# A change to a kernel

A Trainium2 kernel in Tile. Each change is traced through the code before it is run; then its result is given, and at the end why.

## The inputs

The reference program's inputs, by name, type and shape:

~~~text
x: float32 [2, 2048, 512]
ctx_1024: float32 [2, 77, 512]
mask_BxS2_ff1: float32 [2, 77]
g_xattn: float32 [2]
g_ffn: float32 [2]
L0_xattn_Wq: float32 [512, 512]
L0_xattn_bq: float32 [512]
L0_xattn_Wk: float32 [512, 512]
L0_xattn_bk: float32 [512]
L0_xattn_Wv: float32 [512, 512]
L0_xattn_bv: float32 [512]
L0_xattn_Wo: float32 [512, 512]
L0_xattn_bo: float32 [512]
L0_ffn_rhs: float32 [512, 512]
L1_xattn_Wq: float32 [1024, 512]
L1_xattn_Wk: float32 [1024, 512]
L1_xattn_Wv: float32 [1024, 512]
L1_xattn_Wo: float32 [512, 1024]
L1_xattn_bo: float32 [512]
L1_ffn_prototypes: float32 [32, 512]
L1_ffn_B: float32 [32, 16, 512]
L1_ffn_A: float32 [32, 512, 16]
L1_ffn_bias: float32 [32, 512]
L1_ffn_temp: float32 []
~~~

## The kernel

This version passes the check below. Parts that the changes do not touch are left out, as marked.

~~~python
import math
from contextlib import ExitStack
import numpy as np
import concourse.bacc as bacc
import concourse.bass as bass
import concourse.tile as tile
from concourse import bass_isa, bass_utils, mybir
from concourse._compat import with_exitstack
F16 = mybir.dt.float16
F32 = mybir.dt.float32
I32 = mybir.dt.int32
AF = mybir.ActivationFunctionType
ALU = mybir.AluOpType
AX = mybir.AxisListType
PSUM = bass.MemoryType.PSUM
DRAM = bass.MemoryType.DRAM
P = 128
D = 512
NB = 2
T = 2048
S = 77
H = 16
FL = H * S
NBLK = 10
FLP = NBLK * P
LO = FLP - P
MID = LO + FLP - FL
NT = NB * T // P
TPB = T // P
NE = 32
EPS = 1e-5
MAGIC = 12582912.0
LN15 = 15.0 * math.log(2.0)
BIG = 32768.0
G1 = [(0, 6), (6, 12), (12, 16)]
def blk_heads(b):
    lo = b * P
    hi = min(lo + P, FL) - 1
    return lo // S, hi // S + 1
def blk_rows(b):
    return min(P, FL - b * P)
class Clock:
    HOP = 0.0
    slack, infl = 0.0, 1.0
    SAME = {"PE": 0.0, "DVE": 0.127, "ACT": 0.143, "POOL": 0.096, "DMA": 0.0}
    OTHER = {"PE": 0.2, "DVE": 0.15, "ACT": 0.15, "POOL": 0.09, "DMA": 0.0}
    def __init__(self):
        self.free = {e: [[0.0, 1e9]] for e in ("PE", "DVE", "ACT", "POOL", "PORT")}
        self.acc, self.end, self.prog, self.warm, self.floor, self.dmas = {}, 0.0, [], 3.4, 0.0, []
        self.ops, self.last, self.log = [], [], []
    @staticmethod
    def span(ap):
        d = list(ap.ap)
        size = 2 if ap.dtype == F16 else 4
        off, p0, p1 = ap.offset, 0, 1
        if ap.space != DRAM:
            row, n = d.pop(0)
            p0, off = divmod(off, row)
            p1 = p0 + n
        return ap.tensor.name, off * size, (off + sum((n - 1) * s for s, n in d) + 1) * size, p0, p1
    def busy(self, t):
        return max([a[4] for q in self.acc.get(t.tensor.name, ()) for a in q], default=0.0)
    def when(self, ap):
        n, lo, hi, p0, p1 = self.span(ap)
        return max([a[4] for q in self.acc.get(n, ()) for a in q if lo < a[1] and hi > a[0]], default=0.0)
# ... lines 66 to 79 left out
    def spans(self, me, reads, writes):
        rd, wr = [self.span(v) for v in reads], [self.span(v) for v in writes]
        return rd, [(wr[0][0], 0, 2048, 0, P)] if me == "PE" else wr
    def probe(self, stages, reads, writes):
        eng, cost, port = stages[0]
        t = self.ready(eng, *self.spans(eng, reads, writes))
        return self.fit(self.free, eng, t, cost, port)[1] + cost
# ... lines 87 to 100 left out
    def seek(gaps, t, cost):
        i = len(gaps) - 1
        while i and gaps[i - 1][1] >= t + cost:
            i -= 1
        while max(gaps[i][0], t) + cost > gaps[i][1]:
            i += 1
        return i, max(gaps[i][0], t)
    def fit(self, free, me, t, cost, port):
        while True:
            i, f = self.seek(free[me], t, cost)
            if not port:
                return [(me, i)], f
            j, g = self.seek(free["PORT"], f, cost)
            if g <= f:
                return [(me, i), ("PORT", j)], f
            t = g
    @staticmethod
    def take(gaps, i, first, cost):
        s, e = gaps[i]
        gaps[i : i + 1] = [g for g in ([s, first], [first + cost, e]) if g[1] - g[0] > 0.03]
# ... lines 121 to 167 left out
    def refine(self, rounds):
# ... lines 169 to 171 left out
        for i, (_, deps) in enumerate(self.ops):
# ... lines 173 to 177 left out
        for _ in range(rounds):
            order = sorted(range(n), key=lambda i: (-last[i], -i))
            _, me = self.place(order, succ, True)
            order = sorted(range(n), key=lambda i: (-me[i], i))
            start, last = self.place(order, pred, False)
            best = min(best, (max(last), start, list(self.sel)))
            self.log.append(max(last))
        return best
    def add(self, fn, stages, reads, writes, order, alts=None):
        alts = [([(e, c * (1.0 if e == "PE" else self.infl), g) for e, c, g in s], late, f)
                for s, late, f in alts or [(stages, 0.0, fn)]]
        stages = alts[0][0]
# ... lines 190 to 195 left out
        else:
            eng, cost, port = stages[0]
            gaps = self.free[eng]
            if eng == "PE":
                s = gaps[-1][0]
                if t > s + 2.0:
# ... lines 202 to 211 left out
        for sp, w in [(s, False) for s in rd] + [(s, True) for s in wr]:
            q = self.acc.setdefault(sp[0], ([], []))
            if w:
                for k in range(2):
                    q[k][:] = [a for a in q[k] if not (sp[1] <= a[0] and a[1] <= sp[2] and sp[3] <= a[2] and a[3] <= sp[4])]
            q[0 if w else 1].append((*sp[1:], t, me, i))
        self.ops.append((alts, deps))
        self.last.append(t)
        self.end = max(self.end, t)
        self.prog.append((first, len(self.prog), fn, order, stages[0][:2]))
def _cols(ap):
    n = 1
    for s in ap.shape[1:]:
        n *= s
    return n
class Engine:
    def __init__(self, e, name, clock):
        self.e, self.name, self.clock = e, name, clock
    def __getattr__(self, op):
        f = getattr(self.e, op)
        def call(*a, **k):
            outs, ins = self.parts(a, k)
            self.clock.add(lambda: f(*a, **k), self.stages(op, outs, ins, ALU.pow in a), ins, outs, self.name)
        return call
    @staticmethod
    def parts(a, k):
        aps = [v for v in a if hasattr(v, "tensor")]
        kws = {n: v for n, v in k.items() if hasattr(v, "tensor")}
        outs = [kws.pop(n) for n in ("out", "accum_out") if n in kws]
        if "out" not in k and aps:
            outs.insert(0, aps.pop(0))
        return outs, aps + list(kws.values())
    def stages(self, op, outs, ins, power=False):
        o = outs[0]
        n = _cols(o)
        if "dma" in op:
            tr = "transpose" in op
            b = n * o.shape[0] * (2 if o.dtype == F16 else 4)
            return [("HWDGE", 0.62 if tr else 0.45, 0.65),
                    ("DMA", 0.875e-3 * n if tr else b / 360e3, 0.95 + self.clock.slack)]
        nm = self.name
        if nm == "PE":
            half = ins[0].dtype == F32 and ins[1].shape[0] == 64
            return [(nm, max((2 if half else 4 if ins[0].dtype == F32 else 1) * n * 0.4167e-3 + 0.0037, 0.027), 0.0)]
        ni = max([n] + [_cols(v) for v in ins])
        ptr = sum(1 for v in ins[1:] if _cols(v) == 1)
        ps = any(v.space == PSUM for v in ins)
        if nm == "ACT":
            return [(nm, 0.095 + ni * 0.833e-3 + 0.093 * (ptr + (len(outs) > 1)) - 0.045 * ps, 0.0)]
        inner = [v for v in ins if v.space != PSUM and _cols(v) > 1]
        if nm == "DVE":
            c, two = 1.04e-3, o.space != PSUM and not ps and n > 1
            fast = op in ("tensor_copy", "tensor_scalar")
            if fast and two:
                c = 0.52e-3
            if op == "memset":
                c = 0.52e-3 if o.dtype == F16 else 1.04e-3
            if op == "reciprocal":
                c = 6.25e-3
            port = (fast and two) or (op in ("tensor_tensor", "scalar_tensor_tensor") and len(inner) > 1)
            return [(nm, 0.08 + ni * c + 0.06 * ptr + 0.05 * ps, float(port))]
        if op == "partition_all_reduce":
            return [(nm, 0.6 + ni * 6.3e-3, 1.0)]
        bc = any(s == 0 for v in ins for s, _ in list(v.ap)[1:])
        c = (1.66e-3 if bc else 1.9e-3 if o.dtype == F16 else 2.08e-3) if op == "tensor_tensor" else (0.39e-3 if o.dtype == F16 else 0.86e-3) if op == "memset" else 0.9e-3
        b = 0.46 + 0.17 * n if power else 0.26
        return [(nm, b + ni * c, float(op != "memset"))]
def first_of(choices, *a):
    alts = []
    for e, op, late in choices:
        outs, ins = e.parts(a, {})
        st = e.stages(op, outs, ins)
        alts.append((st, late, lambda f=getattr(e.e, op): f(*a)))
    c = e.clock
    best = min(range(len(alts)), key=lambda i: c.probe(alts[i][0], ins, outs) + alts[i][1] * alts[i][0][0][1])
    st, late, fn = alts.pop(best)
    alts.insert(0, (st, late, fn))
    c.add(fn, st, ins, outs, choices[best][0].name, alts)
@with_exitstack
def flamingo(ctx: ExitStack, tc: tile.TileContext, I, out):
    nc = tc.nc
    opt = dict(first=(11, 10, 3, 4, 3),carve=('uuuu', 'utt'),bufs=(11, 11, 4, 5, 4, 2),pol=(9, 0, 0.2, 0, -0.5),pr=(10, 0, 5, 5, 0, 0, 0, 0),keep=5,bias=(1,0.6,1),win=-1,bonus=(0, 0, 0, -2),load='wk0 wv0 wk1_0 wq0 wk1_1 wo0 rhs wv1_1 wq1_1 wq1_0 wv1_0 wo1_0 wo1_1 At Bt',l1=1,res=(0, 1),ref=2,lat=(.05,.1,1),whole=(6,1,1,0,0))
    opt.update(I.get("_opt", {}))
    ck = Clock()
    ck.HOP, ck.slack, ck.infl = opt.get("lat", (0.18, 0.0, 1.0))
    V, SC, G, PE, SY = (Engine(e, n, ck) for e, n in (
        (nc.vector, "DVE"), (nc.scalar, "ACT"), (nc.gpsimd, "POOL"), (nc.tensor, "PE"), (nc.sync, "SP")))
    bias_ = opt.get("bias", (0.0, 0.0, 0.0))
    def tt(*a):
        first_of(((V, "tensor_tensor", bias_[0]), (G, "tensor_tensor", 0.0)), *a)
    def cpy(*a):
        first_of(((V, "tensor_copy", bias_[1]), (SC, "copy", 0.0)), *a)
    def zero(t):
        first_of(((V, "memset", bias_[2]), (G, "memset", 0.0)), t, 0.0)
    cp = ctx.enter_context(tc.tile_pool(name="cp", bufs=1))
    pp = ctx.enter_context(tc.tile_pool(name="pp", bufs=1))
    dr = ctx.enter_context(tc.tile_pool(name="dr", bufs=1, space=DRAM))
    psp = ctx.enter_context(tc.tile_pool(name="psp", bufs=1, space=PSUM))
    banks = [psp.tile([P, 512], F32, tag=f"bank{i}", name=f"bank{i}") for i in range(8)]
    dvb = banks.pop()
    def ct(name, shape, dt=F32):
        return cp.tile(shape, dt, tag=name, name=name)
    def mm(but=None):
        t = min((b for b in banks if b is not but), key=ck.busy)
        banks.remove(t)
        banks.append(t)
        return t
    slots = {}
    def slot_pool(tag, shape, dt, n):
        slots[tag] = {"free": [], "shape": shape, "dt": dt, "left": n, "n": 0}
    def acq(tag, keep=0):
        r = slots[tag]
        while r["left"] + len(r["free"]) <= keep:
            yield False
        if r["left"]:
            r["left"] -= 1
            r["n"] += 1
            t = cp.tile(r["shape"], r["dt"], tag=f"{tag}_{r['n']}", name=f"{tag}_{r['n']}")
            if tag == "pp":
                V.memset(t[:, FL:], 0.0)
            return t
        t = min(r["free"], key=ck.when)
        r["free"] = [q for q in r["free"] if q is not t]
        return t
    def rel(tag, t):
        slots[tag]["free"].append(t)
    def carve(t, tags):
        flat = t.rearrange("p a n -> p (a n)")
        o = 0
        for g in tags:
            g = {"u": "u", "E": "E", "p": "pp", "t": "pt"}[g]
            n = {"u": D, "E": FL, "pp": FLP // 2, "pt": FLP // 2}[g]
            v = flat[:, o : o + n]
            o += n
            if g == "pp":
                v = f16v(v)
                V.memset(v[:, FL:], 0.0)
            elif g == "pt":
                v = f16v(v).rearrange("p (a n) -> p a n", n=P)
            rel(g, v)
    def until(*names):
        while not all(sw.get(n) for n in names):
            yield False
    def f16v(t):
        return t.bitcast(F16)
    nx, nu, ne, npp, npt, nw = opt.get("bufs", (10, 17, 4, 4, 6, 4))
    n1 = opt.get("first", (10, 8, 4, 2, 2))
    for tag, shape, dt, n in (("x", [P, D], F32, n1[0]), ("u", [P, D], F32, n1[1]), ("E", [P, FL], F32, n1[2]),
                              ("pp", [P, FLP], F16, n1[3]), ("pt", [P, NBLK, P], F16, n1[4]),
                              ("W", [P, 4, D], F32, nw)):
        slot_pool(tag, shape, dt, n)
    def split(h, l, src, scale):
        SC.activation(h, src, AF.Copy, scale=scale)
        V.scalar_tensor_tensor(l, src, scale, h, ALU.mult, ALU.subtract)
    sw = {"l1": 0}
    done = {"x": 0, "L0": 0, "L1": 0}
# ... lines 368 to 378 left out
    ipad = pp.tile([P, 320], F16, tag="ipad", name="ipad")
# ... lines 380 to 382 left out
    eye = pp.tile([P, P], F32, tag="eye", name="eye")
    V.tensor_copy(eye, ipad[:, 96:224])
    ctxT = pp.tile([P, 4, NB, S], F32, tag="ctxT", name="ctxT")
# ... lines 386 to 389 left out
    row = pp.tile([P, D + NB * S + 5], F32, tag="row", name="row")
    mk = row[:, D : D + NB * S].rearrange("p (b s) -> p b s", b=NB)
    gv = row[:, D + NB * S : D + NB * S + 4]
    tmpb = row[:, D + NB * S + 4 :]
    def absmax(c0, src):
        n = len(src.shape) - 1
        V.tensor_reduce(mx[: src.shape[0], c0 : c0 + 1], src, (AX.X, AX.XY, AX.XYZ)[n - 1],
                        ALU.max, apply_absolute_value=True)
    def norm2(c0, src, junk=None):
        n = _cols(src)
        j = None
        if junk is None:
            j = yield from acq("E")
            junk = f16v(j)
        jv = junk[: src.shape[0], :n]
        if len(src.shape) == 3:
            jv = jv.rearrange("p (a b) -> p a b", a=src.shape[1])
        c = mx[: src.shape[0], c0 : c0 + 1]
        SC.activation(jv, src, AF.Square, accum_out=c)
        G.tensor_tensor(c, c, phalf[: src.shape[0], :1], ALU.pow)
        if j is not None:
            rel("E", j)
        yield True
    def gmax(name, c0, c1):
        k = c1 - c0
        am = ct(name, [P, k])
        ps = mm()
        PE.transpose(ps[:, :P], mx[:, c0 : c0 + P], eye)
        V.tensor_reduce(cb[:k, :1], ps[:k, :P], AX.X, ALU.max)
        V.tensor_copy(cb[:k, 1:], cb[:k, :1].broadcast_to([k, P - 1]))
        ps = mm()
        PE.transpose(ps[:, :k], cb[:k, :], eye[:k, :k])
        V.tensor_scalar(am, ps[:, :k], 1e-15, None, ALU.max)
        return am
    def pow2_of(name, am):
        k = am.shape[-1]
        e = ct(name + "_e", [P, k])
        V.tensor_scalar(e.bitcast(I32), am.bitcast(I32), 0x7F800000, None, ALU.bitwise_and)
        s = ct(name + "_s", [P, k])
        V.reciprocal(s, e)
        V.tensor_scalar(s, s, 8192.0, None, ALU.mult)
        return s
    def bound(name, am, add=None):
        t = ct(name, [P, 1])
        V.tensor_tensor(t, am[:, 1:2], am[:, 2:3], ALU.max)
        V.tensor_scalar(t, t, am[:, 0:1], 64.0, ALU.mult, ALU.mult)
        if add is not None:
            V.tensor_tensor(t, t, add, ALU.add)
        V.tensor_scalar(t, t, 1e-15, None, ALU.max)
        return pow2_of(name + "2", t)
    W = {}
    A = ct("A", [P, 4, 2, FL], F16)
    U = ct("U", [P, NBLK, 2, D], F16)
    BB = ct("BB", [P, 4, 2, D], F16)
    AA = ct("AA", [P, 4, 2, D], F16)
    Bh, Bl, Ah, Al = BB[:, :, 0], BB[:, :, 1], AA[:, :, 0], AA[:, :, 1]
    def w32(t):
        return t.bitcast(F32).rearrange("p (k n) -> p k n", k=4)
# ... lines 448 to 465 left out
            def at(k):
                q = slots[k]
                return 0.0 if q["left"] else min([ck.when(t) for t in q["free"]], default=1e9)
# ... lines 469 to 481 left out
    def early_over():
        while not sw.get("late") or len(slots["Wu"]["free"]) < 2:
            yield False
    def wget(n):
        while n not in W:
            yield False
        return W[n]
    def wrel(n):
        rel(wtag[n], W.pop(n))
    def proj(wt, evac):
        for m2 in range(2):
            ps = mm()
            for m in range(2):
                mo = 2 * m2 + m
                o = ps[:, m * NB * S : (m + 1) * NB * S]
                for k in range(4):
                    PE.matmul(o, wt[:, k, mo * P : (mo + 1) * P], ctxT[:, k].rearrange("p b s -> p (b s)"),
                              start=(k == 0), stop=(k == 3))
            evac(m2, ps)
            yield True
    def evac_bias(dst, bias):
        def f(m2, ps):
            for m in range(2):
                mo = 2 * m2 + m
                SC.activation(dst[:, mo, :], ps[:, m * NB * S : (m + 1) * NB * S], AF.Identity,
                              bias=bias[:, mo : mo + 1])
        return f
# ... lines 509 to 514 left out
    c0 = ct("c0", [P, 1])
    c1 = ct("c1", [P, 1])
    kf = pp.tile([P, 4, NB * S], F32, tag="kf", name="kf")
    vf = pp.tile([P, 4, NB * S], F32, tag="vf", name="vf")
    kst1_d = dr.tile([P, H, S], F16, tag="kst_d", name="kst_d")
    kb_d = dr.tile([2, H, S], F16, tag="kb_d", name="kb_d")
    v01_d = dr.tile([P, 2 * NBLK * 96], F16, tag="v0_d", name="v0_d")
    A1_d = dr.tile([P, 8, FL], F16, tag="A_d", name="A_d")
    U1_d = dr.tile([4, 2, P, FLP], F16, tag="U_d", name="U_d")
    S_ = {}
# ... lines 525 to 542 left out
        ps2 = mm(), mm()
        bl = f16v(t)[:4, 8 * S + FL : 16 * S + FL].rearrange("p (a g s) -> p a g s", a=2, g=4)
        for g2, ps in enumerate(ps2):
# ... lines 546 to 559 left out
    def prepK():
        w = yield from wget("wk0")
        yield from proj(w, evac_bias(kf, bk))
        wrel("wk0")
        absmax(0, kf)
        yield True
        S_["K"] = pow2_of("sK", gmax("amK", 0, 1))
        yield from until("row")
        V.tensor_scalar(sKb, anyv, S_["K"], None, ALU.mult)
        sw["kf"] = True
        yield from build_k(0, kst)
        sw["k"] = True
# ... lines 572 to 621 left out
                    V.scalar_tensor_tensor(vbd[r, :, c], src, S_["V"][r, :], vbd[r, :, c],
                                           ALU.mult, ALU.subtract)
# ... lines 624 to 661 left out
    def prep0b():
        yield from build_k(1, kst1_d)
        vs = yield from acq("E")
        v01 = f16v(vs)[:, : 2 * NBLK * 96].rearrange("p (a k n) -> p a k n", a=2, k=NBLK)
        yield from build_v(1, v01)
        SY.dma_start(out=v01_d, in_=f16v(vs)[:, : 2 * NBLK * 96])
        rel("E", vs)
        sw["0b"] = True
        yield True
    rsb = ct("rsb", [P, D])
    rq = ct("rq", [P, 4, D], F16)
    def prepR():
        rhs = yield from wget("rhs")
        rmx = yield from acq("u")
        V.tensor_reduce(rmx, rhs.rearrange("p k n -> p n k"), AX.X, ALU.max, apply_absolute_value=True)
        yield True
        ps = mm()
        for k in range(4):
            PE.transpose(ps[:, k * P : (k + 1) * P], rmx[:, k * P : (k + 1) * P], eye)
        sc = ct("rsc", [P, 2, 4])
        V.tensor_reduce(sc[:, 0], ps.rearrange("p (k n) -> p k n", k=4), AX.X, ALU.max)
        V.tensor_scalar(sc[:, 0], sc[:, 0], 1e-12, 1.0 / 127.0, ALU.max, ALU.mult)
        V.reciprocal(sc[:, 1], sc[:, 0])
        yield True
        for i, dst in enumerate((rsb, rmx)):
            w = yield from acq("u")
            cpy(w.rearrange("p (k n) -> p k n", k=4), sc[:, i].unsqueeze(2).broadcast_to([P, 4, P]))
            ps = mm()
            for k in range(4):
                PE.transpose(ps[:, k * P : (k + 1) * P], w[:, k * P : (k + 1) * P], eye)
            cpy(dst, ps)
            rel("u", w)
            yield True
        for k in range(4):
            tt(rhs[:, k], rhs[:, k], rmx, ALU.mult)
            SC.activation(rhs[:, k], rhs[:, k], AF.Identity, bias=magic)
            V.tensor_scalar(rhs[:, k], rhs[:, k], MAGIC, -127.0, ALU.subtract, ALU.max)
            V.tensor_scalar(rq[:, k], rhs[:, k], 127.0, None, ALU.min)
            yield True
        wrel("rhs")
        rel("u", rmx)
        sw["R"] = True
    c3 = ct("c3", [P, 1])
    c4 = ct("c4", [P, 1])
    def compact(name):
        return pp.tile([P, NB, 8, S], F32, tag=name, name=name)
    def evac_heads(kc, i):
        def f(m2, ps):
            mo = 4 * i + 2 * m2
            cpy(kc[:, :, mo : mo + 2, :], ps[:, : 4 * S].rearrange("p (m b s) -> p b m s", m=2, b=2))
        return f
    def fold(wof, kc, b, prs, ms):
        a = mm()
        ps2 = a, mm(a)
        o = 0
        for m in ms:
            for pr in prs:
                for r in range(2):
                    rs = slice(64 * r, 64 * r + 64)
                    PE.matmul(ps2[r][:, o : o + S], wof(pr)[rs, m * P : (m + 1) * P], kc[rs, b, pr, :],
                              start=True, stop=True)
                o += S
        return [ps[:, :o] for ps in ps2]
    def head2(t, pr0, n, r):
        return t[:, 2 * pr0 * S : 2 * (pr0 + n) * S].rearrange("p (m r s) -> p m r s", m=n, r=2)[:, :, r, :]
    def prepA():
        yield from wget("wk1_0")
        kc = compact("k1")
        for i in range(2):
            w = yield from wget(f"wk1_{i}")
            yield from proj(w, evac_heads(kc, i))
            wrel(f"wk1_{i}")
        yield from norm2(4, kc.rearrange("p b m s -> p (b m s)"), A[:, 0].rearrange("p a n -> p (a n)"))
        yield True
        wq1 = []
        for i in range(2):
            w = yield from wget(f"wq1_{i}")
            yield from norm2(5 + i, w, A[:, 1 + i].rearrange("p a n -> p (a n)"))
            wq1.append(w)
            yield True
        sA = bound("sA", gmax("am2", 4, 7))
        S_["A"], S_["k1"] = sA, kc
        V.reciprocal(c3, sA)
        V.tensor_scalar(c3, c3, 2.0 ** -14, None, ALU.mult)
        yield True
        for i in range(2):
            for ki in range(4):
                ps2 = fold(lambda pr: wq1[pr // 4][:, pr % 4, :], kc, 0, range(4 * i, 4 * i + 4), (ki,))
                for r, ps in enumerate(ps2):
                    split(head2(A[:, ki, 0], 4 * i, 4, r), head2(A[:, ki, 1], 4 * i, 4, r),
                          ps.rearrange("p (m s) -> p m s", s=S), sA)
                yield True
# ... lines 754 to 756 left out
    def prepU():
        yield from wget("wv1_0")
        kc = compact("v1")
        for i in range(2):
            w = yield from wget(f"wv1_{i}")
            yield from proj(w, evac_heads(kc, i))
            wrel(f"wv1_{i}")
        yield from norm2(8, kc.rearrange("p b m s -> p (b m s)"))
        absmax(11, bo1)
        yield True
        wo1 = []
        for i in range(2):
            w = yield from wget(f"wo1_{i}")
            yield from norm2(9 + i, w)
            wo1.append(w)
            yield True
        am3 = gmax("am3", 8, 12)
        sU = bound("sU", am3, am3[:, 3:4])
        S_["U"], S_["v1"] = sU, kc
        V.reciprocal(c4, sU)
        V.tensor_scalar(c4, c4, tg[:, 1:2], 2.0 ** -15, ALU.mult, ALU.mult)
        yield True
        yield from early_over()
        for m in range(4):
            hl = []
            for a in range(2):
                t = yield from acq("pp", 1 - a)
                hl.append(t)
            for i in range(2):
                ps2 = fold(lambda pr: wo1[pr // 4][:, pr % 4, :], kc, 0, range(4 * i, 4 * i + 4), (m,))
                if i == 0:
                    V.tensor_scalar(ps2[0][:, :S], ps2[0][:, :S], bo1[:, m : m + 1], None, ALU.add)
                for r, ps in enumerate(ps2):
                    split(head2(hl[0], 4 * i, 4, r), head2(hl[1], 4 * i, 4, r),
                          ps.rearrange("p (m s) -> p m s", s=S), sU)
                yield True
            cpy(hl[0][:, FL:], hl[0][:, LO:MID])
            cpy(hl[1][:, FL : 2 * FL - MID], hl[0][:, MID:FL])
            for a in range(2):
                SY.dma_start_transpose(U[:, :, a, m * P : (m + 1) * P], hl[a])
                rel("pp", hl[a])
            yield True
        wrel("wo1_0")
        wrel("wo1_1")
        sw["U"] = True
    def prep1b():
        for src, kc, sc, bias in ((I["wq1"], S_["k1"], S_["A"], None), (I["wo1T"], S_["v1"], S_["U"], bo1)):
            for pr in range(8):
                w = yield from acq("u")
                SY.dma_start(out=w, in_=src[pr * P : (pr + 1) * P, :])
                yield True
                c2 = slice(2 * pr * S, 2 * (pr + 1) * S)
                st = yield from acq("pp")
                sv = st[:, :FL].rearrange("p (m a n) -> p m a n", m=4, a=2)
                ps2 = fold(lambda _: w, kc, 1, (pr,), range(4))
                if bias is not None and pr == 0:
                    for m in range(4):
                        o = ps2[0][:, m * S : (m + 1) * S]
                        V.tensor_scalar(o, o, bias[:, m : m + 1], None, ALU.add)
                for r, ps in enumerate(ps2):
                    rs = slice(r * S, (r + 1) * S)
                    split(sv[:, :, 0, rs], sv[:, :, 1, rs], ps.rearrange("p (m s) -> p m s", s=S), sc)
                yield True
                rel("u", w)
                d = A1_d[:, :, c2] if bias is None else U1_d[:, :, :, c2].rearrange("m a p n -> p (m a) n")
                SY.dma_start(out=d, in_=sv.rearrange("p m a n -> p (m a) n"))
                if bias is not None and pr == 7:
                    c = FL - 2 * S
                    for a, t0, s0, s1 in ((0, FL, LO, MID), (1, FL, MID, FL), (1, 2 * FL - MID, MID, MID + FLP + MID - 2 * FL)):
                        SY.dma_start(out=U1_d[:, a, :, t0 : t0 + s1 - s0].rearrange("m p n -> p m n"),
                                     in_=sv[:, :, 0, s0 - c : s1 - c])
                rel("pp", st)
                yield True
        sw["1b"] = True
    mph = ct("mph", [P, 4, NE], F16)
    mpl = ct("mpl", [P, 4, NE], F16)
    bst = ct("bst", [96, D], F16)
    np2 = ct("np2", [P, NE])
    c5 = ct("c5", [P, 1])
    c6 = ct("c6", [P, 1])
    c7 = ct("c7", [P, 1])
    rt = ct("rt", [P, 1])
    wts = []
    def prepM():
        ms = yield from acq("u")
        mp = ms[:, : 4 * NE].rearrange("p (k n) -> p k n", k=4)
        SY.dma_start(out=mp, in_=I["protoT"].rearrange("(k p) n -> p k n", p=P))
        bu = yield from acq("u")
        bs = bu[:96, :]
        for i in range(3):
            SY.dma_start(out=bs[32 * i : 32 * i + 32, :], in_=I["mbias"])
        ones = pp.tile([P, P], F32, tag="ones", name="ones")
        V.memset(ones, 1.0)
        for i in range(3):
            w = ct(f"wt{i}", [P, P], F16)
            V.memset(w[:, 96:], 0.0)
            t = ct(f"top{i}", [P, 8])
            V.memset(t, 1.0)
            wts.append((w, t, ct(f"wT{i}", [P, P], F16), dvb[:, 204 + 96 * i : 300 + 96 * i]))
        yield from until("rowd")
        V.tensor_scalar(rt, tmpb, -1.0, None, ALU.mult)
        V.tensor_tensor(rt, rt, tmpb, ALU.max)
        V.tensor_scalar(rt, rt, 0.1, None, ALU.max)
        V.reciprocal(rt, rt)
        Bw = yield from wget("Bt")
        yield from norm2(12, Bw)
        yield True
        Aw = yield from wget("At")
        yield from norm2(13, Aw)
        yield True
# ... lines 867 to 870 left out
        V.tensor_scalar(c7, c7, s4[:, 3:4], 2.0 ** 23, ALU.mult, ALU.mult)
        V.tensor_scalar(s4[:, 1:2], s4[:, 1:2], c7, None, ALU.min)
        V.tensor_scalar(s4[:, 3:4], s4[:, 0:1], s4[:, 1:2], 2.0 ** -23, ALU.mult, ALU.mult)
        yield True
        for w, h, l, c in ((Bw, Bh, Bl, 0), (Aw, Ah, Al, 1)):
            for k in range(4):
                t = yield from acq("u")
                G.tensor_tensor(t, w[:, k], s4[:, c : c + 1].broadcast_to([P, D]), ALU.mult)
                cpy(h[:, k], t)
                tt(l[:, k], t, h[:, k], ALU.subtract)
                rel("u", t)
                yield True
        split(mph, mpl, mp, s4[:, 2:3])
        SC.activation(bst, bs, AF.Copy, scale=s4[:96, 3:4])
        V.scalar_tensor_tensor(bst[64:96, :], bs[64:96, :], s4[64:96, 3:4], bst[64:96, :],
                               ALU.mult, ALU.subtract)
        V.tensor_tensor(mp, mp, mp, ALU.mult)
        ps = mm()
        for k in range(4):
            PE.matmul(ps[:, :NE], ones, mp[:, k, :], start=(k == 0), stop=(k == 3))
        V.tensor_scalar(np2, ps[:, :NE], -1.0, None, ALU.mult)
        V.reciprocal(c5, s4[:, 2:3])
# ... lines 893 to 896 left out
        yield True
        rel("u", ms)
        rel("u", bu)
        sw["M"] = True
    x_t, small, ph = {}, {}, {}
    def sml(c, lo, hi):
        n = x_t[c].tensor.name
        if n not in small:
            small[n] = cp.tile([P, 128], F32, tag=f"s_{n}", name=f"s_{n}")
        return small[n][:, lo:hi]
    where_ = {}
    def pst(c, lo, hi):
        n = x_t[c].tensor.name
        i = where_.setdefault(n, len(where_))
        assert i < 12
        return dvb[:, 17 * i + lo : 17 * i + hi]
    def ln(c):
# ... lines 914 to 919 left out
        rr = sml(c, 8, 9)
        G.tensor_scalar(rr, mv[:, 1:2], EPS, 2.0 ** -22, ALU.add, ALU.mult)
        G.tensor_tensor(rr, rr, mhalf[:, :1], ALU.pow)
        yield True
        m = pst(c, 16, 17)
        V.tensor_scalar(m, mv[:, 0:1], rr, -1.0, ALU.mult, ALU.mult)
        V.scalar_tensor_tensor(xn, xt, rr, m.broadcast_to([P, D]), ALU.mult, ALU.add)
        yield True
        return xn
    def hl_T(xn):
        hl = yield from acq("u")
        h = f16v(hl)
        SC.copy(h[:, :D], xn)
        tt(h[:, D : 2 * D], xn, h[:, :D], ALU.subtract)
        rel("u", xn)
        yield True
        xT = yield from acq("u")
        v = f16v(xT).rearrange("p (a n) -> p a n", n=P)
        SY.dma_start_transpose(v, h)
        rel("u", hl)
        yield True
        return xT, v
    def probs_T(E, pack):
        ph = yield from acq("pp", 1 if sw.get("U") else opt.get("res", (0, 1))[1])
        SC.copy(ph[:, :FL], E)
        if pack:
            tt(ph[:, FL:], E[:, LO:MID], ph[:, LO:MID], ALU.subtract)
        yield True
        PTh = yield from acq("pt", 1)
        SY.dma_start_transpose(PTh, ph)
        pl = yield from acq("pp")
        if pack:
            tt(pl[:, :LO], E[:, :LO], ph[:, :LO], ALU.subtract)
            SC.copy(pl[:, LO:FL], ph[:, LO:FL])
            tt(pl[:, FL : 2 * FL - MID], E[:, MID:], ph[:, MID:FL], ALU.subtract)
        else:
            tt(pl[:, :FL], E, ph[:, :FL], ALU.subtract)
        rel("pp", ph)
        rel("E", E)
        yield True
        PTl = yield from acq("pt")
        SY.dma_start_transpose(PTl, pl)
        rel("pp", pl)
        yield True
        return PTh, PTl
    def softmax(E3, o, h0, h1, raw, nm, su, scale, shift):
        o3 = o.rearrange("p (h s) -> p h s", s=S)
        V.tensor_reduce(raw[:, h0:h1], o3, AX.X, ALU.max, negate=True)
        V.tensor_scalar(nm[:, h0:h1], raw[:, h0:h1], scale, shift, ALU.mult, ALU.add)
        for h in range(h0, h1):
            SC.activation(E3[:, h, :], o3[:, h - h0, :], AF.Exp, bias=nm[:, h : h + 1],
                          scale=scale, accum_out=su[:, h : h + 1])
    def mm12(ps, xv, wh, wl, stop=True):
        n = 0
        for x0, w_ in ((0, wh), (0, wl), (4, wh)):
            for k in range(4):
                PE.matmul(ps, xv[:, x0 + k, :], w_(k), start=(n == 0), stop=stop and n == 11)
                n += 1
    def L0(c):
        xt = x_t[c]
        xn = yield from ln(c)
        xT, xv = yield from hl_T(xn)
        yield from until("q", "row")
        tt(xt, xt, gb0, ALU.add)
        qs = []
        for i in range(2):
            t = yield from acq("u")
            qs.append(t)
        ps = mm()
        mm12(ps, xv, lambda k: wq0h[:, k, :], lambda k: wq0l[:, k, :])
        rel("u", xT)
        for i in range(2):
            q = f16v(qs[i]).rearrange("p (h n) -> p h n", n=P)
            G.memset(q[:, :, 96:], BIG)
            src = ps[:, 256 * i : 256 * i + 256].rearrange("p (h d) -> p h d", d=32)
            SC.activation(q[:, :, :64].rearrange("p h (r d) -> p h r d", r=2),
                          src.unsqueeze(2).broadcast_to([P, 8, 2, 32]), AF.Copy, scale=2.0 ** -20)
            V.scalar_tensor_tensor(q[:, :, 64:96], src, 2.0 ** -20, q[:, :, :32], ALU.mult, ALU.subtract)
        yield True
        qv = []
        for i in range(2):
            t = yield from acq("u")
            qv.append((t, f16v(t).rearrange("p (h n) -> p h n", n=P)))
            SY.dma_start_transpose(qv[i][1], f16v(qs[i]))
            rel("u", qs[i])
        yield True
        if c == TPB:
            while done["L0"] < TPB or not sw.get("0b"):
                yield False
            SY.dma_start(out=kst, in_=kst1_d)
            SY.dma_start(out=v0.rearrange("p a k n -> p (a k n)"), in_=v01_d)
            sw["L0"] = True
        while c > TPB and not sw.get("L0"):
            yield False
        yield from until("k")
        E = yield from acq("E", 0 if sw.get("U") else opt.get("res", (0, 0))[0])
        E3 = E.rearrange("p (h s) -> p h s", s=S)
        raw, nm, su = pst(c, 0, 16), sml(c, 32, 48), sml(c, 48, 64)
        for h0, h1 in G1:
            ps = mm()
            for h in range(h0, h1):
                PE.matmul(ps[:, (h - h0) * S : (h - h0 + 1) * S], qv[h // 8][1][:, h % 8, :], kst[:, h, :],
                          start=True, stop=True)
            softmax(E3, ps[:, : (h1 - h0) * S], h0, h1, raw, nm, su, c0, LN15)
            if h1 == H:
                for t, _ in qv:
                    rel("u", t)
            yield True
        V.reciprocal(su, su)
        PTh, PTl = yield from probs_T(E, False)
        yield from until("v")
        on = yield from acq("u")
        ps = mm()
        n = 0
        for p_, v_ in ((PTh, 0), (PTh, 1), (PTl, 0)):
            for k in range(NBLK):
                h0, h1 = blk_heads(k)
                r = blk_rows(k)
                PE.matmul(ps[:, h0 * 32 : h1 * 32], p_[:r, k, :], v0[:r, v_, k, : (h1 - h0) * 32],
                          start=(n == 0), stop=(n == 3 * NBLK - 1), skip_group_check=True)
                n += 1
        rel("pt", PTh)
        rel("pt", PTl)
        done["L0"] += 1
        V.tensor_tensor(
            on.rearrange("p (h d) -> p h d", d=32), ps.rearrange("p (h d) -> p h d", d=32),
            su.unsqueeze(2).broadcast_to([P, H, 32]), ALU.mult)
        yield True
        oT, ov = yield from hl_T(on)
        yield from until("o")
        ps = mm()
        mm12(ps, ov, lambda k: wo0h[:, k, :], lambda k: wo0l[:, k, :])
        rel("u", oT)
        V.scalar_tensor_tensor(xt, ps, c1, xt, ALU.mult, ALU.add)
        yield True
    def F0(c):
        xt = x_t[c]
        xn = yield from ln(c)
        am = sml(c, 9, 10)
        V.tensor_reduce(am, xn, AX.X, ALU.max, apply_absolute_value=True)
        V.tensor_scalar(am, am, 2048.0 * 1e-12, 1.0 / 127.0, ALU.max, ALU.mult)
        iv = sml(c, 10, 11)
        V.reciprocal(iv, am)
        V.tensor_scalar(am, am, cf, None, ALU.mult)
        SC.activation(xn, xn, AF.Identity, bias=magic, scale=iv)
        yield True
        hl = yield from acq("u")
        h = f16v(hl)[:, :D]
        SC.activation(h, xn, AF.Identity, bias=unmagic)
        rel("u", xn)
        qT = yield from acq("u")
        qv = f16v(qT)[:, :D].rearrange("p (a n) -> p a n", n=P)
        SY.dma_start_transpose(qv, h)
        rel("u", hl)
        yield True
        yield from until("R")
        t = yield from acq("u")
        ps = mm()
        for k in range(4):
            PE.matmul(ps, qv[:, k, :], rq[:, k, :], start=(k == 0), stop=(k == 3))
        rel("u", qT)
        V.scalar_tensor_tensor(t, ps, am, rsb, ALU.mult, ALU.mult)
        tt(xt, xt, t, ALU.add)
        rel("u", t)
        yield True
    def L1(c):
        xt = x_t[c]
        xn = yield from ln(c)
        xT, xv = yield from hl_T(xn)
        yield from until("A")
        while sw["l1"] >= opt.get("l1", 99) and not sw.get("U"):
            yield False
        sw["l1"] += 1
        if c == TPB:
            while done["L1"] < TPB or not sw.get("1b"):
                yield False
            SY.dma_start(out=A.rearrange("p k a n -> p (k a n)"), in_=A1_d.rearrange("p k n -> p (k n)"))
            for m in range(4):
                for a in range(2):
                    SY.dma_start_transpose(U[:, :, a, m * P : (m + 1) * P], U1_d[m, a])
            sw["L1"] = True
        while c > TPB and not sw.get("L1"):
            yield False
        E = yield from acq("E", 0 if sw.get("U") else opt.get("res", (0, 0))[0])
        E3 = E.rearrange("p (h s) -> p h s", s=S)
        raw, nm, su = pst(c, 0, 16), sml(c, 32, 48), sml(c, 48, 64)
        for h0, h1 in G1:
            ps = mm()
            o = ps[:, : (h1 - h0) * S]
            cs = slice(h0 * S, h1 * S)
            mm12(o, xv, lambda k: A[:, k, 0, cs], lambda k: A[:, k, 1, cs])
            softmax(E3, o, h0, h1, raw, nm, su, c3, 0.0)
            if h1 == H:
                rel("u", xT)
            yield True
        V.reciprocal(raw, su)
        V.tensor_scalar(su, raw, 2.0 ** 15, None, ALU.mult)
        tt(E3, E3, su.unsqueeze(2).broadcast_to([P, H, S]), ALU.mult)
        yield True
        yield from until("U")
        PTh, PTl = yield from probs_T(E, True)
        ps = mm()
        banks.pop()
        for i, (p_, u_) in enumerate(((PTh, 0), (PTh, 1), (PTl, 0))):
            for k in range(NBLK - 1):
                PE.matmul(ps, p_[:, k, :], U[:, k, u_, :], start=(i + k == 0), stop=False)
            yield True
        k, r = NBLK - 1, 2 * FL - LO - MID
        PE.matmul(ps, PTh[:, k, :], U[:, k, 0, :], start=False, stop=False)
        PE.matmul(ps, PTl[:r, k, :], U[:r, k, 1, :], start=False, stop=True)
        rel("pt", PTh)
        rel("pt", PTl)
        done["L1"] += 1
        V.scalar_tensor_tensor(xt, ps, c4, xt, ALU.mult, ALU.add)
        banks.append(ps)
        yield True
    def M1(c):
        xt = x_t[c]
        xn = yield from ln(c)
        xq = sml(c, 11, 12)
        rr, var = sml(c, 8, 9), sml(c, 7, 8)
        V.tensor_scalar(xq, rr, rr, 2.0 ** -13, ALU.mult, ALU.mult)
        V.tensor_scalar(xq, xq, var, None, ALU.mult)
        xT, xv = yield from hl_T(xn)
        yield from until("M")
        while not wts:
            yield False
        wt, top, wT, pw = wts.pop(0)
        ps = mm()
        o = ps[:, :NE]
        mm12(o, xv, lambda k: mph[:, k, :], lambda k: mpl[:, k, :])
        n0, nd, wp = pw[:, :NE], pw[:, NE : 2 * NE], pw[:, 2 * NE :]
        V.scalar_tensor_tensor(n0, o, c5, np2, ALU.mult, ALU.add)
        V.tensor_scalar(nd, n0, xq, 0.0, ALU.subtract, ALU.min)
        m8 = sml(c, 16, 24)
        V.max(m8, nd)
# ... lines 1156 to 1164 left out
        V.tensor_scalar(e, dd[:, 0:1], dd[:, 1:2], None, ALU.subtract)
        SC.activation(e, e, AF.Exp, scale=rt)
        r = sml(c, 15, 16)
        V.tensor_scalar(r, e, 1.0, None, ALU.add)
        V.reciprocal(r, r)
        V.tensor_scalar(e, e, r, None, ALU.mult)
# ... lines 1171 to 1175 left out
        hw = yield from acq("u")
        ps = mm()
        mm12(ps, xv, lambda k: Bh[:, k, :], lambda k: Bl[:, k, :])
        rel("u", xT)
        SC.activation(wt[:, 0:NE], w, AF.Copy, scale=2.0 ** 14)
        V.scalar_tensor_tensor(wt[:, NE : 2 * NE], w, 2.0 ** 14, wt[:, 0:NE], ALU.mult, ALU.subtract)
        SC.copy(wt[:, 2 * NE : 3 * NE], wt[:, 0:NE])
        SY.dma_start_transpose(wT, wt)
        V.scalar_tensor_tensor(
# ... lines 1185 to 1187 left out
        hT, hv = yield from hl_T(hw)
        ps = mm()
        mm12(ps, hv, lambda k: Ah[:, k, :], lambda k: Al[:, k, :], stop=False)
        PE.matmul(ps, wT[:96, :], bst, start=False, stop=True)
        rel("u", hT)
        wts.append((wt, top, wT, pw))
        V.scalar_tensor_tensor(xt, ps, c6, xt, ALU.mult, ALU.add)
        b, r = divmod(c, TPB)
        SY.dma_start(out=out[b, r * P : (r + 1) * P, :], in_=xt)
        rel("x", x_t.pop(c))
        yield True
    def chain(c):
        while done["x"] != c:
            yield False
        xt = yield from acq("x")
        done["x"] += 1
        b, r = divmod(c, TPB)
        SY.dma_start(out=xt, in_=I["x"][b, r * P : (r + 1) * P, :])
        x_t[c] = xt
        yield True
        for i, f in enumerate((L0, F0, L1, M1)):
            ph[c] = i
            yield from f(c)
    def grow(dst):
        for i, t_ in enumerate(("x", "u", "E", "pp", "pt")):
            slots[t_]["left"] += dst[i] - size[i]
            size[i] = dst[i]
    def more():
# ... lines 1216 to 1221 left out
        carve(S_["k1"][:, 0], opt.get("c1", "u"))
        carve(S_["v1"][:, 0], opt.get("c2", "u"))
        grow(opt.get("mid", size))
        yield from until("1b")
        carve(S_["k1"][:, 1], opt.get("c1", "u"))
        carve(S_["v1"][:, 1], opt.get("c2", "u"))
        grow((nx, nu, ne, npp, npt))
    def second():
        yield from until("M")
        yield from prep0b()
        yield from prep1b()
    size = list(n1)
    def where(g):
        o = []
        while g is not None:
            o.append(f"{g.__name__}:{g.gi_frame.f_lineno}")
            g = g.gi_yieldfrom
        return o
    nch = opt.get("nch") or NT
    stg, late, age, urge, end = opt.get("pol", (9.0, 0.0, 0.5, 0.0, 0.0))
    pr = opt.get("pr", (0,) * 9)
    jobs = [[0.0, -urge - u_, g, 0] for u_, g in zip((0,) + tuple(pr), (
        loader(), prepK(), prepQ(), prepB(), prepV(), prepR(), prepA(), prepU(), prepM()))]
    jobs += [[0.0, -99.0, more(), 0], [0.0, late, second(), 0]]
# ... lines 1246 to 1249 left out
    def step(j):
        return (j[2].__name__, j[3])
    def est(j):
        t = j[0] + (j[1] if j[2].__name__ != "chain" else 0.0)
        eng, cost = steps.get(step(j), ("", 0.0))
        for s, e in ck.free.get(eng, ()):
            if max(s, t) + cost <= e:
                return max(s, t)
        return t
    def key(j):
        if j[2].__name__ != "chain":
            return j[0] + j[1]
        return j[0] - bonus[ph.get(j[1], 0)] + (age if len(jobs) + len(blocked) > nx else end) * j[1]
    tab = opt.get("tab")
    span_ = {}
    def ident(j):
        return (j[2].__name__, j[1] if j[2].__name__ == "chain" else 0, j[3])
# ... lines 1267 to 1273 left out
        def prio(e, j):
            if j[2].__name__ != "chain":
                return (-1000.0, e)
            a_ = age if len(jobs) + len(blocked) > nx else end
            return (a_ * j[1] - bonus[ph.get(j[1], 0)], e)
# ... lines 1279 to 1288 left out
        ck.end = 0.0
        ck.floor = 0.0 if tab else j[0] if j[2].__name__ == "second" or (j[2].__name__ == "chain" and j[1] not in x_t) else 0.0
# ... lines 1291 to 1325 left out
        ck.rst = st
# ... lines 1327 to 1333 left out
    for t, _, fn in sorted(prog, key=lambda q: q[:2]):
# ... lines 1335 to 1337 left out
def build(shapes, nch=None, opt=None):
    nc = bacc.Bacc("TRN2", target_bir_lowering=False, num_devices=1)
    I = {n: nc.dram_tensor(n + "_dram", list(s), F32, kind="ExternalInput").ap() for n, s in shapes.items()}
    I["_opt"] = dict(opt or {}, nch=nch)
    out = nc.dram_tensor("out_0_dram", [NB, T, D], F32, kind="ExternalOutput").ap()
    with tile.TileContext(nc, auto_bufs=True, schedule_with_timeline_sim=True) as tc:
        flamingo(tc, I, out)
    nc.finalize()
    return nc
# ... lines 1347 to 1370 left out
def kernel(**inputs):
    a = lay(inputs)
    nc = build({k: v.shape for k, v in a.items()})
    r = bass_utils.run_bass_kernel_spmd(nc, [{k + "_dram": v for k, v in a.items()}], core_ids=[0])
    return r.results[0]["out_0_dram"]
~~~

## The check

Each version is built for the chip and then run in the instruction-level simulator with its race detector on. The run must end, and the outputs must be finite and agree with the reference within bounds. A version can fail by a data race, a semaphore race, a deadlock, NaN or inf, wrong values, a read of memory that it has not written, or a refusal by the build. The simulator fills memory that was never written with NaN and refuses most reads of bytes that still belong to an earlier tile. Tile gives a tile its slot at its first write; tiles of one tag take their slots in the order in which the code first writes them, while other ready work may be reordered; a deadlock over slots is found when the kernel is built.

## Change 1, to the kernel above

~~~diff
--- before.py
+++ after.py
@@ -800,7 +800,14 @@
         wrel("wo1_1")
         sw["U"] = True
     def prep1b():
+        kt = yield from acq("E")
+        zero(kt)
+        k4 = kt.rearrange("p (m r s) -> p m r s", m=8, r=2)
         for src, kc, sc, bias in ((I["wq1"], S_["k1"], S_["A"], None), (I["wo1T"], S_["v1"], S_["U"], bo1)):
+            for r in range(2):
+                rs = slice(64 * r, 64 * r + 64)
+                cpy(k4[rs, :, r, :], kc[rs, 1])
+            yield True
             for pr in range(8):
                 w = yield from acq("u")
                 SY.dma_start(out=w, in_=src[pr * P : (pr + 1) * P, :])
@@ -808,15 +815,18 @@
                 c2 = slice(2 * pr * S, 2 * (pr + 1) * S)
                 st = yield from acq("pp")
                 sv = st[:, :FL].rearrange("p (m a n) -> p m a n", m=4, a=2)
-                ps2 = fold(lambda _: w, kc, 1, (pr,), range(4))
-                if bias is not None and pr == 0:
-                    for m in range(4):
-                        o = ps2[0][:, m * S : (m + 1) * S]
-                        V.tensor_scalar(o, o, bias[:, m : m + 1], None, ALU.add)
-                for r, ps in enumerate(ps2):
-                    rs = slice(r * S, (r + 1) * S)
-                    split(sv[:, :, 0, rs], sv[:, :, 1, rs], ps.rearrange("p (m s) -> p m s", s=S), sc)
-                yield True
+                for m2 in range(2):
+                    ps = mm()
+                    for j in range(2):
+                        m = 2 * m2 + j
+                        o = ps[:, 2 * j * S : 2 * (j + 1) * S]
+                        PE.matmul(o, w[:, m * P : (m + 1) * P], kt[:, c2], start=True, stop=True)
+                        if bias is not None and pr == 0:
+                            V.tensor_scalar(o[:, :S], o[:, :S], bias[:, m : m + 1], None, ALU.add)
+                    ms = slice(2 * m2, 2 * m2 + 2)
+                    split(sv[:, ms, 0, :], sv[:, ms, 1, :],
+                          ps[:, : 4 * S].rearrange("p (k n) -> p k n", k=2), sc)
+                    yield True
                 rel("u", w)
                 d = A1_d[:, :, c2] if bias is None else U1_d[:, :, :, c2].rearrange("m a p n -> p (m a) n")
                 SY.dma_start(out=d, in_=sv.rearrange("p m a n -> p (m a) n"))
@@ -827,6 +837,7 @@
                                      in_=sv[:, :, 0, s0 - c : s1 - c])
                 rel("pp", st)
                 yield True
+        rel("E", kt)
         sw["1b"] = True
     mph = ct("mph", [P, 4, NE], F16)
     mpl = ct("mpl", [P, 4, NE], F16)
@@ -962,13 +973,14 @@
         rel("pp", pl)
         yield True
         return PTh, PTl
-    def softmax(E3, o, h0, h1, raw, nm, su, scale, shift):
-        o3 = o.rearrange("p (h s) -> p h s", s=S)
-        V.tensor_reduce(raw[:, h0:h1], o3, AX.X, ALU.max, negate=True)
-        V.tensor_scalar(nm[:, h0:h1], raw[:, h0:h1], scale, shift, ALU.mult, ALU.add)
-        for h in range(h0, h1):
-            SC.activation(E3[:, h, :], o3[:, h - h0, :], AF.Exp, bias=nm[:, h : h + 1],
-                          scale=scale, accum_out=su[:, h : h + 1])
+    def maxima(o, h0, h1, raw):
+        V.tensor_reduce(raw[:, h0:h1], o.rearrange("p (h s) -> p h s", s=S), AX.X, ALU.max, negate=True)
+    def softmax(E3, os, raw, nm, su, scale, shift):
+        V.tensor_scalar(nm, raw, scale, shift, ALU.mult, ALU.add)
+        for (h0, h1), o in zip(G1, os):
+            for h in range(h0, h1):
+                SC.activation(E3[:, h, :], o[:, (h - h0) * S : (h - h0 + 1) * S], AF.Exp, bias=nm[:, h : h + 1],
+                              scale=scale, accum_out=su[:, h : h + 1])
     def mm12(ps, xv, wh, wl, stop=True):
         n = 0
         for x0, w_ in ((0, wh), (0, wl), (4, wh)):
@@ -1015,16 +1027,18 @@
         E = yield from acq("E", 0 if sw.get("U") else opt.get("res", (0, 0))[0])
         E3 = E.rearrange("p (h s) -> p h s", s=S)
         raw, nm, su = pst(c, 0, 16), sml(c, 32, 48), sml(c, 48, 64)
+        os = []
         for h0, h1 in G1:
             ps = mm()
             for h in range(h0, h1):
                 PE.matmul(ps[:, (h - h0) * S : (h - h0 + 1) * S], qv[h // 8][1][:, h % 8, :], kst[:, h, :],
                           start=True, stop=True)
-            softmax(E3, ps[:, : (h1 - h0) * S], h0, h1, raw, nm, su, c0, LN15)
-            if h1 == H:
-                for t, _ in qv:
-                    rel("u", t)
-            yield True
+            os.append(ps[:, : (h1 - h0) * S])
+            maxima(os[-1], h0, h1, raw)
+        for t, _ in qv:
+            rel("u", t)
+        softmax(E3, os, raw, nm, su, c0, LN15)
+        yield True
         V.reciprocal(su, su)
         PTh, PTl = yield from probs_T(E, False)
         yield from until("v")
@@ -1103,15 +1117,16 @@
         E = yield from acq("E", 0 if sw.get("U") else opt.get("res", (0, 0))[0])
         E3 = E.rearrange("p (h s) -> p h s", s=S)
         raw, nm, su = pst(c, 0, 16), sml(c, 32, 48), sml(c, 48, 64)
+        os = []
         for h0, h1 in G1:
-            ps = mm()
-            o = ps[:, : (h1 - h0) * S]
+            o = mm()[:, : (h1 - h0) * S]
             cs = slice(h0 * S, h1 * S)
             mm12(o, xv, lambda k: A[:, k, 0, cs], lambda k: A[:, k, 1, cs])
-            softmax(E3, o, h0, h1, raw, nm, su, c3, 0.0)
-            if h1 == H:
-                rel("u", xT)
-            yield True
+            maxima(o, h0, h1, raw)
+            os.append(o)
+        rel("u", xT)
+        softmax(E3, os, raw, nm, su, c3, 0.0)
+        yield True
         V.reciprocal(raw, su)
         V.tensor_scalar(su, raw, 2.0 ** 15, None, ALU.mult)
         tt(E3, E3, su.unsqueeze(2).broadcast_to([P, H, S]), ALU.mult)
~~~

### Trace

1. Hunks in order.
 a. `prep1b` takes a tile of tag E ([P, 1232] F32), zeroes it, views it as `k4` (8, 2, 77), and copies the two partition halves of `kc[:, 1]` onto the diagonal, once per source.
 b. The 64-row `fold` pair becomes two banks per `pr`, each with two 128-row matmuls of 154 columns; the bias add and `split` are re-sliced, with a yield per bank.
 c. `rel("E", kt)` at the end.
 d. `softmax` is divided into `maxima` and a later `softmax` over all three groups.
 e. `L0` takes three banks with `mm()`, keeps them in `os`, and runs the exponentials afterwards.
 f. `L1` does the same with `mm12`.

2. Hunk a, indices. `kc` is [P, 2, 8, 77], so `kc[rs, 1]` is [64, 8, 77] and `k4[rs, :, r, :]` is [64, 8, 77]. For pr=0, `kt[:, c2]` is columns 0..153: the first 77 hold head 0 on partitions 0..63 and zeros below; the next 77 hold zeros on 0..63 and head 1 on 64..127. For pr=7 the columns are 1078..1231, the last of 1232. `zero(kt)` writes all 1232 columns before the copies. The second source rewrites only the diagonal, so the zeros survive. Every byte read by the matmul is written.

3. Hunk b, arithmetic and PSUM. `w[:, m * P : (m + 1) * P]` is [128, 128]. The 128-row contraction against a zero half gives the same dot products as the old 64-row slices. Outputs for j=0,1 are columns 0..153 and 154..307, which is 1232 bytes of a 2048-byte bank. Does `start=True` for j=1 damage j=0? The Trainium skill's PSUM page says that `first_mm` clears bits over the bank and not data; nothing accumulates onto j=0 afterwards, so it stands. The bias goes to `o[:, :S]`, head 0 when pr=0, as the old `ps2[0]` did. The VectorE write sits between two PE writes of one bank, and Tile orders same-bank accesses within a tensor.

4. Destination of `split`. `sv` is (4, 2, 154); `sv[:, ms, 0, :]` is [P, 2, 154] and the source view is [P, 2, 154]. m2=0 fills m=0,1 and m2=1 fills m=2,3, so the store of `sv` is complete. The slice `sv[:, :, 0, s0 - c : s1 - c]` at pr=7 has c=1078, and LO=1152 starts at 74; unchanged. The yield between m2=0 and m2=1 holds only `w`, `st` and `kt`; each bank is evacuated before its yield.

5. Could holding an E slot stop progress? The first count of E is 3. A chain holding E waits for "pp" and "pt" and then releases E. `prep1b` holding one E waits for "u" and "pp". Chains that wait for "1b" stop before their `acq("E")` in `L1`. At least two E slots still circulate while `kt` is held, and running chains return "pp" without needing `prep1b`. No cycle appears in the printed lines. Lines of `more` and the carving setup are left out, so the exact later count is not formed.

6. The read of `kc[:, 1]` against reuse: `more` carves `[:, 1]` only after `until("1b")`, and that flag is set after the last copy is issued. This closes.

7. Hunk d, statistics. `maxima` writes `raw[:, 0:6]`, `6:12`, `12:16`, which is all 16 columns before `V.tensor_scalar(nm, raw, ...)`. `raw` lies in `dvb`, `nm` in SBUF. Each exponential takes `nm[:, h : h + 1]` and `su[:, h : h + 1]`; the local offset `(h - h0) * S` matches. Legal and covered.

8. Hunks e and f, banks. Are the three banks in `os` distinct? `mm` is `min((b for b in banks if b is not but), key=ck.busy)`, then the bank is moved to the end of the list. The move only settles ties; a bank still awaiting its exponentials is not removed. `busy` is the latest end among accesses already recorded. In the old code the exponentials of a group were recorded before the next `mm()`, so repeating a bank was ordered correctly. Now only the matmuls and the `maxima` are recorded.

9. Neighbouring code separates the two cases: `fold` passes `mm(a)` to exclude its first bank, and `L1` uses `banks.pop()` around the accumulation that spans yields. Neither device is in the new loops.

10. A run with numbers, L0. One group's PE work is about 6 × 0.036 = 0.2 us. `maxima` costs 0.08 + 462 × 0.00104 + 0.05 = 0.61 us. The exponentials cost 0.095 + 0.064 + 0.093 × 2 − 0.045 = 0.30 us each, so 1.8, 1.8 and 1.2 us for the groups. Seven banks remain after `dvb`. Take chain X finishing its PE work at time 0: its banks are busy until about 2.4, 4.2 and 5.4. Chain Y follows with three more, busy later still. Chain Z takes the seventh bank g, whose `maxima` ends near 3.95 behind Y's on DVE. The second `mm()` finds X's first bank at 2.4 and takes it, and it becomes busy until about 4.6. The third `mm()` compares g at 3.95 with X's second bank at 4.2, and returns g again.

11. Consequence: the matmuls of heads 12..15 overwrite columns 0..307 of g, ordered after the `maxima` of heads 0..5. The exponentials for heads 0..3 then read scores of heads 12..15 with the old maxima. All accesses are ordered by Tile, so no race is reported, and the memory is written. The values are finite unless a score exceeds the foreign maximum by enough to overflow the F16 copy `SC.copy(ph[:, :FL], E)`.

12. Is the burst of step 10 reached? Chains stop at `until("q", "row")` and `until("k")`, so several can be released together while preparation work also loads ACT. `L1` in addition withdraws banks with `banks.pop()`, leaving fewer than seven. Against this, an L1 group spends 12 × 0.196 = 2.3 us on PE, which lets older banks drain, and a PE-bound stretch leaves idle banks. There are 64 loops with two later picks each. The deciding order comes from `pick` and `add`, which are partly left out, so the repeat is likely but not proved.

13. Weighing. `prep1b` closes on indices, zeros and banks, and the E hold closes on the surviving slots. The open fault is the unprotected bank held across `mm()` calls: possible at 128 picks, favoured by the released burst. The forecast is a silent overwrite giving finite wrong attention weights; F16 overflow to inf is a lesser possibility. If every pick finds an idle bank, the version passes.

Verdict before the run: it gives wrong values (chance of passing: 43 in 100).

### Result

The version produced NaN or inf.

~~~text
NonfiniteError: pp_4_183 has 815 nonfinite elements, 0.5168171672077922%
~~~

## Trying a fix

Steps 8, 10 and 11 found it: an unreserved bank repeats inside `os`. The message's 815 elements at 0.5168 percent imply 157696 = 128 × 1232, the size of `ph[:, :FL]` in a `pp` tile. Likely `L0` overflowed there, since `LN15` leaves only a factor of two below F16 overflow.

~~~diff
--- before.py
+++ after.py
@@ -1028,7 +1028,10 @@
         E3 = E.rearrange("p (h s) -> p h s", s=S)
         raw, nm, su = pst(c, 0, 16), sml(c, 32, 48), sml(c, 48, 64)
-        os = []
+        while len(banks) < 3:
+            yield False
+        os, held = [], []
         for h0, h1 in G1:
             ps = mm()
+            held.append(banks.pop())
             for h in range(h0, h1):
                 PE.matmul(ps[:, (h - h0) * S : (h - h0 + 1) * S], qv[h // 8][1][:, h % 8, :], kst[:, h, :],
@@ -1039,4 +1042,5 @@
             rel("u", t)
         softmax(E3, os, raw, nm, su, c0, LN15)
+        banks.extend(held)
         yield True
         V.reciprocal(su, su)
@@ -1118,7 +1122,10 @@
         E3 = E.rearrange("p (h s) -> p h s", s=S)
         raw, nm, su = pst(c, 0, 16), sml(c, 32, 48), sml(c, 48, 64)
-        os = []
+        while len(banks) < 3:
+            yield False
+        os, held = [], []
         for h0, h1 in G1:
             o = mm()[:, : (h1 - h0) * S]
+            held.append(banks.pop())
             cs = slice(h0 * S, h1 * S)
             mm12(o, xv, lambda k: A[:, k, 0, cs], lambda k: A[:, k, 1, cs])
@@ -1127,4 +1134,5 @@
         rel("u", xT)
         softmax(E3, os, raw, nm, su, c3, 0.0)
+        banks.extend(held)
         yield True
         V.reciprocal(raw, su)
~~~

Each `mm()` moves its bank to the end and `banks.pop()` withdraws it, so three distinct banks stay reserved until the exponentials are recorded. All return before a yield. The wait for three banks covers those withdrawn by the later `L1` accumulation, whose chains need nothing more to return them. New risks are a changed schedule that exhausts slots while `kt` is held, and a fault in `prep1b` hidden so far. Both look smaller than the cured fault. Chance of passing: 86 in 100.

The patched version passed the check.

The run confirms that reserving three banks removes the nonfinite values; it does not single out `L0` or `L1`, and the patched version was not run on a chip. Which pick repeated a bank is not shown either, since the lines that set the order are partly left out. The patch cures the fault and keeps the change. It gives up some choice of banks: a chain may wait for three while it holds E. `ps2 = mm(), mm()` also asks for two banks without excluding the first, so it deserves the same look; the lines after it are partly left out.

## Why change 1 failed

The rule comes from the code's `mm`: it returns the bank with the least recorded `ck.busy` and reserves nothing, so a bank whose reads are not yet recorded needs its own protection. In the original, each group's `softmax` was recorded before the next `mm()`, which protected the bank. The instruction stream itself overwrites live scores, so a chip would be harmed too; not run.

The trace in hindsight. Steps 8 and 9 found the cause; step 13 misranked the symptom. Step 11 wrote "finite unless a score exceeds the foreign maximum by enough to overflow the F16 copy" and never computed how much is enough. In `L0` a scaled score only ln 2, about 0.69, above its supposed maximum suffices, so overflow was the first outcome to expect, yet step 13 ranked it below finite wrong weights.

Step 10 also miscounts. In `L0` the scale is the tile `c0`, so `ptr` is 2 and the accumulator output adds a third 0.093: about 0.39 us per exponential, not 0.30. Its bank ends also ignore that `nm` needs all three `maxima`, roughly 1.7 us of VectorE work by `stages`. The exponentials therefore start and end later than assumed, so the banks of earlier chains have later recorded ends than step 10 gives, while a held bank is recorded only up to its `maxima`. Both corrections make a repeat likelier than in that example.

Step 5 is incomplete, though the runs did not turn on it. A chain in `L1` holds its E tile across `yield from until("U")` as well as across the waits for "pp" and "pt", so the claim that at least two E slots still circulate while `kt` is held does not follow from the printed lines. The option `l1=1` lets only one `L1` chain past its gate before "U" is set, which limits that hold to one tile. The patched version adds one more wait, for banks, to the time a chain holds E, and it still built and passed.

To carry over. When a change defers reads of PSUM banks picked by recorded busy time, check that the picker excludes every bank with a read that is not yet recorded, or record the reads before the next pick. If stale statistics then feed an exponential, compute the headroom of the narrow format before choosing between wrong values and inf.
